# A change to a kernel

A Trainium2 kernel in raw Bass. Each change is traced through the code before it is run; then its result is given, and at the end why.

## The inputs

From the reference program:

~~~python
kernel_name = 'mk_adaln_d1_jaxref_r4_e0a3e5'
~~~

The reference program's inputs, by name, type and shape:

~~~text
L0_attn_x: float32 [8, 512, 1024]
L0_attn_w1: float32 [1024, 1024]
L0_attn_w2: float32 [1024, 1024]
L0_attn_b2: float32 [1024]
L0_attn_sparse_mask: float32 [1024, 1024]
L0_ffn_U1: float32 [1024, 256]
L0_ffn_V1: float32 [256, 5504]
L0_ffn_U2: float32 [2752, 256]
L0_ffn_V2: float32 [256, 1024]
L0_ffn_b1: float32 [5504]
L0_ffn_b2: float32 [1024]
L0_c: float32 [8, 1024]
L0_wmod: float32 [1024, 6144]
~~~

## The kernel

This version passes the check below. Parts that the changes do not touch are left out, as marked.

~~~python
from contextlib import ExitStack
import concourse.bass as bass
from concourse import mybir
F32 = mybir.dt.float32
F32R = mybir.dt.float32r
I32 = mybir.dt.int32
ACT = mybir.ActivationFunctionType
ALU = mybir.AluOpType
AX = mybir.AxisListType
P = 128
EPS = 1e-5
GATE_FLOOR = 0.25
def adaln_block(nc, x, w1, w2t, b2, mask, u1, v1, u2, v2, b1_main, b1_tail, b2f, ct, wmod, out):
    NB, TOK, D = x.shape
    FB = D // P
    TT = TOK // P
    R = u1.shape[1]
    RB = R // P
    INTER = u2.shape[0]
    IB = -(-INTER // P)
    HALF = 512
    NH = D // HALF
    width = [min(P, INTER - P * i) for i in range(IB)]
    assert width[-1] == P // 2 and TOK == HALF and IB % 2 == 0 and NB % 2 == 0 and RB == 2
    def band_cols(s):
        return max(0, P * (s - 1)), min(D, P * (s + 2))
# ... lines 27 to 34 left out
    NCOL = 4 * FB + RB
    x_tiles = x.rearrange("b (n p) d -> b p n d", p=P)
    out_tiles = out.rearrange("b (n p) d -> b n p d", p=P)
    x2_dram = nc.dram_tensor("x2_dram", [NB, TOK, D], F32, kind="Internal").ap()
    x2_store = x2_dram.rearrange("b (n p) d -> b p n d", p=P)
    x2_tiles = x2_dram.rearrange("b (n p) d -> b n p d", p=P)
    pt_dram = nc.dram_tensor("pt_dram", [NB, P, 2, RB, TOK], F32, kind="Internal").ap()
    gb_dram = nc.dram_tensor("gb_dram", [NB, 1, D], F32, kind="Internal").ap()
    with ExitStack() as ctx:
        def sem(name):
            return ctx.enter_context(nc.semaphore(name))
        def buf(scope, name, shape, dt=F32):
            return scope.enter_context(nc.sbuf_tensor(name, shape, dt))
        bank = ctx.enter_context(nc.psum_tensor("bank", [P, 8, HALF], F32))
# ... lines 49 to 111 left out
        with ExitStack() as p2a:
            raw = buf(p2a, "raw", [P, 3, RB * HALF])
        x2t = buf(p2, "x2t", [P, TT, D])
        pt = buf(p2, "pt", [P, 2, 2, RB, TOK], F32R)
        u2_hi = buf(p2, "u2_hi", [P, IB, R], F32R)
        u2_lo = buf(p2, "u2_lo", [P, IB, R], F32R)
        v2_hi = buf(p2, "v2_hi", [P, RB, D], F32R)
        v2_lo = buf(p2, "v2_lo", [P, RB, D], F32R)
        act = buf(p2, "act", [P, 2, TOK])
        act_hi = buf(p2, "act_hi", [P, 4, TOK], F32R)
        act_lo = buf(p2, "act_lo", [P, 4, TOK], F32R)
        z_hi = buf(p2, "z_hi", [P, RB, TOK], F32R)
        z_lo = buf(p2, "z_lo", [P, RB, TOK], F32R)
# ... lines 125 to 167 left out
        mv1_ready = sem("mv1_ready")
        mv2_ready = sem("mv2_ready")
        ve_ready = sem("ve_ready")
        rstd1_ready = sem("rstd1_ready")
        rstd2_ready = sem("rstd2_ready")
        n1_ready = sem("n1_ready")
        n2_ready = sem("n2_ready")
        turned = sem("turned")
        hi_ready = sem("hi_ready")
        lo_ready = sem("lo_ready")
        now1_ready = sem("now1_ready")
        now_beta_ready = sem("now_beta_ready")
        now_ga_ready = sem("now_ga_ready")
        now2_ready = sem("now2_ready")
        now_beta2_ready = sem("now_beta2_ready")
        y_done = sem("y_done")
        gelu_done = sem("gelu_done")
        g_ready = sem("g_ready")
        back_done = sem("back_done")
        x2_ready = sem("x2_ready")
        p_done = sem("p_done")
        pt_hi_ready = sem("pt_hi_ready")
        pt_lo_ready = sem("pt_lo_ready")
        pt_out = sem("pt_out")
        raw_in = [sem(f"raw_in{i}") for i in range(3)]
        w_hi_ready = sem("w_hi_ready")
        w_ready = sem("w_ready")
        pt_in = [sem("pt_in0"), sem("pt_in1")]
        gate_done = sem("gate_done")
        up_done = sem("up_done")
        silu_done = sem("silu_done")
        act_done = sem("act_done")
        act_hi_ready = sem("act_hi_ready")
        act_lo_ready = sem("act_lo_ready")
        z_step = sem("z_step")
        z_hi_ready = sem("z_hi_ready")
        z_lo_ready = sem("z_lo_ready")
        o_mm = sem("o_mm")
        ffn_sum = sem("ffn_sum")
        ffn_ready = sem("ffn_ready")
        out_ready = sem("out_ready")
        b2f_in = sem("b2f_in")
        gb_in = sem("gb_in")
        x2t_in = [sem(f"x2t_in{n}") for n in range(TT)]
        out_stored = sem("out_stored")
        NCHUNK = wmod.shape[1] // HALF
        wm_view = wmod.rearrange("(k p) n -> p k n", p=P)
        SA, CA, GA_KIND, SB, CB, GB_KIND = range(6)
        KINDS = [CA, SA, GA_KIND, CB, SB, GB_KIND]
        WM_PLACE = [0, 1] * (NCHUNK // 2 - 1) + [2, 2]
        def chunk_cols(q):
            return slice(KINDS[q // 2] * D + q % 2 * HALF, KINDS[q // 2] * D + (q % 2 + 1) * HALF)
        late_chunk = xs[:].rearrange("p n d -> p (n d)").rearrange("p (k c) -> p k c", k=FB)
        def wm_chunk(q):
            return late_chunk if WM_PLACE[q] == 2 else wm_sb[:, WM_PLACE[q]]
        def before(q):
            return [c for c in range(q) if WM_PLACE[c] == WM_PLACE[q]]
        BACK_LAG, T1_LAG = 1, 2
        def at_start(b, early=True):
            return isinstance(b, int) and b == 0 and early
        def turn1(b):
            return 0 if isinstance(b, int) and b == 0 else b * 16 - 8
        def turn2(b):
            return b * 16 + (8 if isinstance(b, int) and b == NB - 1 else 16)
        UP = INTER + width[-1]
        GROUPS = [(a, min(a + HALF, INTER)) for a in range(0, INTER, HALF)]
        v1_view = v1.rearrange("(k p) f -> p k f", p=P)
        v2_view = v2.rearrange("(k p) f -> p k f", p=P)
        pieces = []
        piece_of = {}
        for q, (a, e) in enumerate(GROUPS):
            for name, base, at in (("gate", 0, 0), ("up", INTER, UP)):
                whole = (e - a) // P * P
                spans = [(a, e, a)] if name == "gate" or whole == e - a else \
                    [(a, a + whole, a), (a + whole, e, INTER - UP)]
                pieces.append([(v1_view[:, :, base + f:base + l], P, RB, l - f, RB * (f - a),
                                v1_hi[:, :, at + to:at + to + l - f], v1_lo[:, :, at + to:at + to + l - f])
                               for f, l, to in spans])
                piece_of[name, q] = len(pieces)
            full, rest = (e - a) // P, (e - a) % P
            i0 = a // P
            parts = [(u2[a:a + full * P, :].rearrange("(i p) r -> p i r", p=P), P, full, R, 0,
                      u2_hi[:, i0:i0 + full, :], u2_lo[:, i0:i0 + full, :])]
            if rest:
                parts.append((u2[a + full * P:e, :].rearrange("(i p) r -> p i r", i=1), rest, 1, R, full * R,
                              u2_hi[0:rest, i0 + full:i0 + full + 1, :],
                              u2_lo[0:rest, i0 + full:i0 + full + 1, :]))
            pieces.append(parts)
            piece_of["u2", q] = len(pieces)
        for h in range(NH):
            pieces.append([(v2_view[:, :, h * HALF:(h + 1) * HALF], P, RB, HALF, 0,
                            v2_hi[:, :, h * HALF:(h + 1) * HALF], v2_lo[:, :, h * HALF:(h + 1) * HALF])])
        PIECES = len(pieces)
        def raw_part(slot, part):
            _, rows, blocks, n, off, _, _ = part
            return raw[0:rows, slot, off:off + blocks * n].rearrange("p (k n) -> p k n", k=blocks)
        raw_count = []
        seen = [0, 0, 0]
        for m, parts in enumerate(pieces):
            seen[m % 3] += 16 * len(parts)
            raw_count.append(seen[m % 3])
        BAND_ORDER = [6, 7] + list(range(6))
        block = ctx.enter_context(nc.Block())
        @block.sync
        def _(sp):
            sp.dma_start(c_sb[:], ct.rearrange("(k p) b -> p k b", p=P)).then_inc(const_in, 16)
            sp.dma_start(b2_sb[:], b2[:, :]).then_inc(const_in, 16)
            sp.dma_start(b1_sb[:, 0:IB - 1, :], b1_main[:, :, :]).then_inc(const_in, 16)
            sp.dma_start(b1_sb[0:width[-1], IB - 1:IB, :], b1_tail[:, :, :]).then_inc(const_in, 16)
            for k in range(FB):
                rows = slice(k * P, (k + 1) * P)
                sp.dma_start(w1_sb[:, k, :], w1[rows, :]).then_inc(w_in[k], 16)
                sp.dma_start(w2t_sb[:, k, :], w2t[rows, :]).then_inc(w_in[k], 16)
            sp.dma_start(x0[:], x_tiles[0]).then_inc(x0_in, 16)
            for half in range(2):
                k = slice(half * FB // 2, (half + 1) * FB // 2)
                sp.dma_start(mask_sb[:, k, :], mask.rearrange("(k p) t -> p k t", p=P)[:, k, :])\
                    .then_inc(mask_in[half], 16)
            def wm_load(q):
                if before(q):
                    sp.wait_ge(mod_mm, before(q)[-1] + 1)
                sp.dma_start(wm_chunk(q), wm_view[:, :, chunk_cols(q)]).then_inc(wm_in[WM_PLACE[q]], 16)
            for q in range(2):
# ... lines 291 to 298 left out
            def raw_load(m):
                if m >= 3:
                    sp.wait_ge(w_ready, m - 2)
                for part in pieces[m]:
                    sp.dma_start(raw_part(m % 3, part), part[0]).then_inc(raw_in[m % 3], 16)
            def iteration(b, has_y, has_prev, has_load, chunks=(), weights=False):
                if weights:
                    wm_load(NCHUNK - 1)
                if has_y:
                    if has_prev:
                        sp.wait_ge(x2_out, b * 32)
                    else:
                        sp.wait_ge(u1_ready, 1)
                    for half in range(2):
                        n = slice(half * TT // 2, (half + 1) * TT // 2)
                        sp.dma_start(xr[:, n, :], x_tiles[b, :, n, :]).then_inc(xr_in[half], 16)
                for q in chunks:
                    if q == NCHUNK - 2:
                        sp.wait_ge(n1_ready, NB * 4)
                    wm_load(q)
                if has_load:
                    sp.wait_ge(n1_ready, b * 4 + 8)
                    sp.dma_start(xs[:], x_tiles[b + 2]).then_inc(xs_in, 16)
                if weights:
                    sp.wait_ge(y_done, FB * NB)
                    sp.dma_start(pt[:, 0].bitcast(F32), pt_dram[0]).then_inc(pt_in[0], 16)
                    for m in range(3):
                        raw_load(m)
                if has_y:
                    sp.wait_ge(x2_ready, b * 8 + 4)
                    sp.dma_start(x2_store[b, :, 0:TT // 2, :], xr[:, 0:TT // 2, :]).then_inc(x2_out, 16)
                if has_prev:
                    sp.wait_ge(pt_lo_ready, b * 2)
                    sp.dma_start(pt_dram[b - 1], pt_st[:].bitcast(F32)).then_inc(pt_out, 16)
                if has_y:
                    sp.wait_ge(n2_ready, b * 4 + 4)
                    sp.dma_start(x2_store[b, :, TT // 2:TT, :], xr[:, TT // 2:TT, :]).then_inc(x2_out, 16)
# ... lines 336 to 354 left out
            sp.dma_start(b2f_bc[:], b2f[:, :].broadcast_to([P, D])).then_inc(b2f_in, 16)
            sp.wait_ge(w_ready, PIECES)
            def tile_in(b, n):
                sp.dma_start(x2t[:, n, :], x2_tiles[b, n]).then_inc(x2t_in[n], 16)
            def batch(b, q, last):
                if not last and not at_start(b):
                    sp.wait_ge(gate_done, b * IB)
                    sp.dma_start(pt[:, 1 - q].bitcast(F32), pt_dram[b + 1]).then_inc(pt_in[1 - q], 16)
                if not at_start(b):
                    sp.wait_ge(ffn_ready, b * 8)
                sp.dma_start(gb_bc[:], gb_dram[b].broadcast_to([P, D])).then_inc(gb_in, 16)
                for n in range(TT):
                    sp.wait_ge(out_ready, b * 8 + 2 * n + 2)
                    sp.dma_start(out_tiles[b, n], x2t[:, n, :]).then_inc(out_stored, 16)
                    if not last:
                        sp.wait_ge(out_stored, b * 64 + 16 * n + 16)
                        tile_in(b + 1, n)
# ... lines 372 to 380 left out
        def _(pe):
            def three(acc, s_hi, s_lo, m_hi, m_lo, start, stop):
                nc.tensor.matmul(acc, s_hi, m_hi, start=start, stop=False)
                nc.tensor.matmul(acc, s_hi, m_lo, start=False, stop=False)
                return nc.tensor.matmul(acc, s_lo, m_hi, start=False, stop=stop)
            def attn_product(acc, s, a, e):
                for k in range(FB):
                    last = nc.tensor.matmul(acc, w1_sb[:, k, s * P:(s + 1) * P], w2t_sb[:, k, a:e],
                                            start=(k == 0), stop=(k == FB - 1))
                return last
# ... lines 391 to 406 left out
            def mod_product(q, rows_bank):
                pe.wait_ge(wm_in[WM_PLACE[q]], 16 * len(before(q)) + 16)
                if q >= 2:
                    pe.wait_ge(mod_rows_ready, q - 1)
                for k in range(FB):
                    j = k % 4
                    last = nc.tensor.matmul(bank[32 * j:32 * j + 32, rows_bank, :], c_pad[:, k, :],
                                            wm_chunk(q)[:, k, :], start=(k < 4), stop=(k >= 4),
                                            skip_group_check=True)
                last.then_inc(mod_mm, 1)
            def mod_turn(q, turn_bank):
                pe.wait_ge(mod_rows_ready, q + 1)
                if q >= 2:
                    pe.wait_ge(mod_read, q - 1)
                for j in range(4):
                    cols = slice(j * P, (j + 1) * P)
                    last = nc.tensor.transpose(bank[:, turn_bank, cols], mod_rows[:, q % 2, cols], ident[:])
                last.then_inc(mod_turned, 1)
            def mod_pair(q):
                mod_product(q, 6)
                mod_product(q + 1, 7)
                mod_turn(q, 4)
                mod_turn(q + 1, 5)
# ... lines 430 to 437 left out
            def turn(number, k, src=nrm):
                if not (isinstance(number, int) and number < 2):
                    pe.wait_ge(lo_ready, number - 1)
                for n in range(TT):
                    last = nc.tensor.transpose(bank[:, 2 + k % 2, n * P:(n + 1) * P],
                                               src[:, n, k * P:(k + 1) * P], ident[:])
                last.then_inc(turned, 1)
# ... lines 445 to 453 left out
            def shift_product(v, acc, w_hi, w_lo, s, start, stop):
                nc.tensor.matmul(acc, sh_hi[:, v, s, :], w_hi, start=start, stop=False, skip_group_check=True)
                nc.tensor.matmul(acc, sh_hi[:, v, s, :], w_lo, start=False, stop=False, skip_group_check=True)
                return nc.tensor.matmul(acc, sh_lo[:, v, s, :], w_hi, start=False, stop=stop, skip_group_check=True)
            def attn_shift(s, a, e, start, stop):
                h = a // HALF
                return shift_product(0, bank[0:NB, 4 + h, a - h * HALF:e - h * HALF], attn_hi[:, s, a:e],
                                     attn_lo[:, s, a:e], s, start, stop)
            def by_bank(parts):
                return [(s, max(a, h * HALF), min(e, (h + 1) * HALF)) for h in range(NH) for s, a, e in parts
                        if max(a, h * HALF) < min(e, (h + 1) * HALF)]
# ... lines 465 to 471 left out
            with nc.tensor.If(dense != 0):
                pe.wait_ge(dn_lo, len(off_band))
                for part in by_bank(off_band):
                    attn_shift(*part, False, False)
# ... lines 476 to 479 left out
            def beta2_product():
                pe.wait_ge(sh_lo_ready, 2)
                pe.wait_ge(u1_ready, 1)
                for k in range(FB):
                    last = shift_product(1, bank[0:NB, 6, 0:R], u1_hi[:, k, :], u1_lo[:, k, :], k,
                                         k == 0, k == FB - 1)
                last.then_inc(beta_mm, 1)
            def beta_turn(v, turn_bank, blocks):
                pe.wait_ge(beta_rows_ready, v + 1)
                for t in range(blocks):
                    last = nc.tensor.transpose(bank[:, turn_bank, t * NB:(t + 1) * NB],
                                               beta_rows[:, t // 4, t % 4 * P:(t % 4 + 1) * P], ident[0:NB, 0:NB])
                last.then_inc(beta_turned, 1)
# ... lines 493 to 512 left out
            def turn_back(b, k):
                if not at_start(b, k < 2):
                    pe.wait_ge(x2_ready, b * 8 + k - 1)
                if k == 0:
                    pe.wait_ge(g_ready, b * 8 + 8)
                    if at_start(b):
                        pe.wait_ge(mod_read, 6)
                n = k // 2
                for j in range(4):
                    last = nc.tensor.transpose(bank[:, 4 + k % 2, j * P:(j + 1) * P],
                                               g[:, 4 * (k % 2) + j, n * P:(n + 1) * P], ident[:])
                last.then_inc(back_done, 1)
            def p_product(b, k):
                pe.wait_ge(lo_ready, turn2(b) + k + 1)
                if k == 0 and not at_start(b):
                    pe.wait_ge(pt_lo_ready, b * 2)
                for r in range(RB):
                    cols = slice(r * P, (r + 1) * P)
                    last = three(bank[:, 6 + r, :], u1_hi[:, k, cols], u1_lo[:, k, cols],
                                 h2_hi[:, k, :], h2_lo[:, k, :], k == 0, k == FB - 1)
                if k == FB - 1:
                    last.then_inc(p_done, 1)
# ... lines 535 to 602 left out
            def h_waits(b, q, i):
                if i == 0:
                    pe.wait_ge(pt_in[q], (b - q) * 8 + 16)
                if not at_start(b, i < 2):
                    pe.wait_ge(act_done, b * IB + i - 1)
            def h_part(q, i, acc, name, v_hi, v_lo):
                if i % 4 == 0 or i == IB - 1:
                    pe.wait_ge(w_ready, piece_of[name, i // 4])
                for r in range(RB):
                    last = three(acc, v_hi[:, r], v_lo[:, r], pt[:, q, 0, r, :], pt[:, q, 1, r, :],
                                 r == 0, r == RB - 1)
                return last
            def gate_product(b, q, i):
                cols = slice(i * P, i * P + P)
                h_waits(b, q, i)
                h_part(q, i, bank[:, i % 2, :], "gate", v1_hi[:, :, cols], v1_lo[:, :, cols]).then_inc(gate_done, 1)
            def up_product(b, q, i):
                cols = slice(UP + i * P, UP + i * P + P)
                h_part(q, i, bank[:, 2 + i % 2, :], "up", v1_hi[:, :, cols], v1_lo[:, :, cols]).then_inc(up_done, 1)
            def h_product(b, q, i):
                if i < IB - 1:
                    gate_product(b, q, i)
                    up_product(b, q, i)
                else:
                    h_waits(b, q, i)
                    cols = slice(i * P, i * P + P)
                    h_part(q, i, bank[:, i % 2, :], "up", v1_hi[:, :, cols], v1_lo[:, :, cols]).then_inc(gate_done, 1)
            def z_product(b, q, i):
                pe.wait_ge(act_lo_ready, b * IB + i + 1)
                if i % 4 == 0:
                    pe.wait_ge(w_ready, piece_of["u2", i // 4])
                if at_start(b, i == 0):
                    pe.wait_ge(gb_ready, 1)
                elif i == 0:
                    pe.wait_ge(z_lo_ready, b * 2)
                w = width[i]
                slot = (q * IB + i) % 4
                for r in range(RB):
                    cols = slice(r * P, (r + 1) * P)
                    last = three(bank[:, 4 + r, :], u2_hi[0:w, i, cols], u2_lo[0:w, i, cols],
                                 act_hi[0:w, slot, :], act_lo[0:w, slot, :], i == 0, i == IB - 1)
                last.then_inc(z_step, 1)
            def out_product(b):
                pe.wait_ge(z_lo_ready, b * 2 + 2)
                pe.wait_ge(w_ready, PIECES)
                if at_start(b):
                    pe.wait_ge(pt_lo_ready, 2 * NB)
                for m in range(TT * NH):
                    n, h = m // NH, m % NH
                    if not at_start(b, m < 2):
                        pe.wait_ge(ffn_sum, b * 8 + max(m - 1, 0))
                    toks, cols = slice(n * P, (n + 1) * P), slice(h * HALF, (h + 1) * HALF)
                    for r in range(RB):
                        last = three(bank[:, 6 + m % 2, :], z_hi[:, r, toks], z_lo[:, r, toks],
                                     v2_hi[:, r, cols], v2_lo[:, r, cols], r == 0, r == RB - 1)
                    last.then_inc(o_mm, 1)
            def batch(b, q, last):
                for i in range(2, IB):
                    h_product(b, q, i)
                    z_product(b, q, i - 2)
                if not last:
                    gate_product(b + 1, 1 - q, 0)
                z_product(b, q, IB - 2)
                z_product(b, q, IB - 1)
                if not last:
                    up_product(b + 1, 1 - q, 0)
                    h_product(b + 1, 1 - q, 1)
                out_product(b)
            pe.wait_ge(x2_ready, FB * NB)
            pe.wait_ge(mod_placed, NCHUNK)
            nc.tensor.transpose(bank[0:FB * NB, 4, 0:P], gb_feat[:].rearrange("p k b -> p (k b)"),
                                ident[:]).then_inc(gb_turned, 1)
            for i in range(2):
# ... lines 676 to 692 left out
        def _(ae):
            ae.wait_ge(const_in, 64)
            ae.wait_ge(zero_made, 1)
            nc.scalar.activation(c_pad[:, :, 0:NB], c_sb[:], ACT.Silu).then_inc(c_ready, 1)
            for n, s in enumerate(BAND_ORDER):
                a, e = band_cols(s)
                ae.wait_ge(masked_ready, n + 1)
                nc.scalar.activation(attn_hi[:, s, a:e], masked[:, s, a:e],
                                     ACT.Copy).then_inc(attn_hi_ready, 1)
            ae.wait_ge(flag_known, 1)
            dense = nc.scalar.value_load(dense_flag[0:1, 0:1].bitcast(I32))
            with nc.scalar.If(dense != 0):
                for n, (s, a, e) in enumerate(off_band):
                    ae.wait_ge(dn_masked, n + 1)
                    nc.scalar.activation(attn_hi[:, s, a:e], masked[:, s, a:e],
                                         ACT.Copy).then_inc(dn_hi, 1)
            def shift_hi(v):
                ae.wait_ge(mod_placed, (4, 10)[v])
                nc.scalar.activation(sh_hi[:, v], sh[:, v], ACT.Copy).then_inc(sh_hi_ready, 1)
            def hi(number, k, h_hi, scale):
                ae.wait_ge(turned, number + k + 1)
                nc.scalar.activation(h_hi[:, k, :], bank[:, 2 + k % 2, :], ACT.Copy,
                                     scale=scale[:, k:k + 1]).then_inc(hi_ready, 1)
            def gelu(b, t):
                ae.wait_ge(y_done, b * 8 + t + 1)
                nc.scalar.activation(g[:, t, :], bank[:, t % 2, :], ACT.Gelu,
                                     bias=now_beta[:, t:t + 1]).then_inc(gelu_done, 1)
            def load_now1(b):
                if not at_start(b):
                    ae.wait_ge(lo_ready, turn1(b - 1) + FB)
                    ae.wait_ge(y_done, b * 8)
                nc.scalar.activation(now1[:], table[:, b, SCALE1:SCALE1 + FB], ACT.Copy).then_inc(now1_ready, 1)
                ae.wait_ge(now1_ready, b + 1)
            def iteration(b, has_y, has_prev, has_next):
                def load_ga():
                    nc.scalar.activation(now_ga[:], table[:, b, GA:GA + FB], ACT.Copy).then_inc(now_ga_ready, 1)
                if has_y:
                    if not has_prev:
                        ae.wait_ge(table_ready, 1)
                    else:
                        ae.wait_ge(back_done, b * 8)
                    nc.scalar.activation(now_beta[:], table[:, b, BETA1:BETA1 + FB],
                                         ACT.Copy).then_inc(now_beta_ready, 1)
                    if has_prev:
                        load_ga()
                    ae.wait_ge(now_beta_ready, b + 1)
                for t in range(FB):
                    if has_y:
                        gelu(b, t)
                    if has_y and not has_prev and t == 3:
                        ae.wait_ge(mod_placed, 6)
                        load_ga()
                    if has_prev and 3 <= t <= 6:
                        if t == 3:
                            ae.wait_ge(mod_placed, 8)
                            if not at_start(b - 1):
                                ae.wait_ge(pt_lo_ready, b * 2 - 2)
                            cols = FB if at_start(b - 1) else FB + RB
                            nc.scalar.activation(now2[:, 0:cols], table[:, b - 1, SCALE2:SCALE2 + cols],
                                                 ACT.Copy).then_inc(now2_ready, 1)
                            ae.wait_ge(now2_ready, b)
                        for k in (2 * (t - 3), 2 * (t - 3) + 1):
                            hi(turn2(b - 1), k, h2_hi, now2)
                    if at_start(b - 1, t == 4):
                        shift_hi(1)
                if has_next:
                    load_now1(b + 1)
                if has_y and not has_next:
                    for m in range(EARLY[0]):
                        weight_hi(m)
                elif not has_next:
                    for m in range(*EARLY):
                        weight_hi(m)
                for step in range(FB + T1_LAG):
                    if has_next and step >= T1_LAG:
                        hi(turn1(b + 1), step - T1_LAG, h1_hi, now1)
                    if has_prev and step == FB:
                        ae.wait_ge(p_done, b)
                        if at_start(b - 1):
                            ae.wait_ge(table_ready, 2)
                            nc.scalar.activation(now2[:, FB:FB + RB], table[:, 0, BETA2:BETA2 + RB],
                                                 ACT.Copy).then_inc(now_beta2_ready, 1)
                            ae.wait_ge(now_beta2_ready, 1)
                        else:
                            ae.wait_ge(pt_out, b * 16 - 16)
                        for r in range(RB):
                            nc.scalar.activation(pt_st[:, 0, r, :], bank[:, 6 + r, :], ACT.Identity,
                                                 bias=now2[:, FB + r:FB + r + 1]).then_inc(pt_hi_ready, 1)
            def weight_hi(m):
                if m == 0:
                    ae.wait_ge(y_done, FB * NB)
                    ae.wait_ge(mod_mm, NCHUNK)
                if m == piece_of["u2", 0] - 1:
                    ae.wait_ge(x2_out, 32 * NB)
                    ae.wait_ge(turned, 2 * FB * NB)
                    ae.wait_ge(back_done, FB * NB)
                if m == piece_of["u2", len(GROUPS) - 1] - 1:
                    ae.wait_ge(p_done, NB)
                if m == PIECES - NH:
                    ae.wait_ge(pt_out, 16 * NB)
                ae.wait_ge(raw_in[m % 3], raw_count[m])
                for part in pieces[m]:
                    nc.scalar.activation(part[5], raw_part(m % 3, part), ACT.Copy).then_inc(w_hi_ready, 1)
            EARLY = (2, 5)
            ae.wait_ge(mod_placed, 2)
            load_now1(0)
            for k in range(FB):
                hi(0, k, h1_hi, now1)
            shift_hi(0)
            iteration(0, True, False, True)
            iteration(1, True, True, True)
            with ae.Fori(2, NB - 1) as b:
                iteration(b, True, True, True)
            iteration(NB - 1, True, True, False)
            iteration(NB, False, True, False)
            def silu(b, q, i):
                w = width[i]
                ae.wait_ge(gate_done, b * IB + i + 1)
                if not at_start(b, i < 2):
                    ae.wait_ge(act_lo_ready, b * IB + i - 1)
                nc.scalar.activation(act[0:w, i % 2, :], bank[0:w, i % 2, :], ACT.Silu,
                                     bias=b1_sb[0:w, i, 0:1]).then_inc(silu_done, 1)
            def act_hi_part(b, q, i):
                w = width[i]
                slot = (q * IB + i) % 4
                ae.wait_ge(act_done, b * IB + i + 1)
                if not at_start(b, i < 4):
                    ae.wait_ge(z_step, b * IB + max(i - 3, 0))
                nc.scalar.activation(act_hi[0:w, slot, :], act[0:w, i % 2, :], ACT.Copy).then_inc(act_hi_ready, 1)
            def batch(b, q, last):
                for i in range(1, IB):
                    silu(b, q, i)
                    act_hi_part(b, q, i - 1)
                    if at_start(b, EARLY[1] + i - 1 < PIECES):
                        weight_hi(EARLY[1] + i - 1)
                act_hi_part(b, q, IB - 1)
                if not last:
                    silu(b + 1, 1 - q, 0)
                ae.wait_ge(z_step, b * IB + IB)
                if not at_start(b):
                    ae.wait_ge(o_mm, b * 8)
                for r in range(RB):
                    nc.scalar.activation(z_hi[:, r, :], bank[:, 4 + r, :], ACT.Copy).then_inc(z_hi_ready, 1)
            silu(0, 0, 0)
            batch(0, 0, False)
            with ae.Fori(1, NB // 2) as i:
                batch(i * 2 - 1, 1, False)
                batch(i * 2, 0, False)
            batch(NB - 1, 1, True)
        @block.vector
        def _(dve):
            steps = [0]
            def link(ins):
                steps[0] += 1
                ins.then_inc(dve_step, 1)
                dve.wait_ge(dve_step, steps[0])
            def stats1(b, halves):
                for m in halves:
                    src = x0 if at_start(b) else xs
                    if m == 0 and at_start(b):
                        dve.wait_ge(x0_in, 16)
                    elif m == 0:
                        dve.wait_ge(xs_in, b * 16)
                    n, h = m // NH, m % NH
                    nc.vector.bn_stats(bn1[:, n, h, :], src[:, n, h * HALF:(h + 1) * HALF]).then_inc(bn_done, 1)
            def aggregate(bn, mv, n, count, ready):
                if count is not None:
                    dve.wait_ge(bn_done, count)
                    nc.vector.memset(tick[:], 0.0)
                nc.vector.bn_aggr(mv[:, n, :], bn[:, n, :, :].rearrange("p h s -> p (h s)")).then_inc(ready, 1)
            def normalise(src, mv, rstd, ready, dst=nrm):
                for n in range(TT):
                    nc.vector.tensor_scalar(dst[:, n, :], src[:, n, :], mv[:, n, 0:1], rstd[:, n:n + 1],
                                            ALU.subtract, ALU.mult).then_inc(ready, 1)
            stats1(0, range(TT * NH))
            for n in range(TT):
                aggregate(bn1, mv1, n, 8 if n == 0 else None, mv1_ready)
            dve.wait_ge(rstd1_ready, 1)
            normalise(x0, mv1, rstd1, n1_ready, x0)
            for n, (s, a, e) in enumerate(off_band):
                dve.wait_ge(mask_in[2 * s // FB], 16)
                link(nc.vector.tensor_scalar(off_junk[:, 0:e - a], mask_sb[:, s, a:e], 0.0, 0.0, ALU.not_equal,
                                             ALU.max, accum_out=off_any[:, n:n + 1]))
            nc.vector.tensor_reduce(off_max[:], off_any[:], AX.X, ALU.max).then_inc(off_known, 1)
            def mask_product(src_bank, s, a, e, ready):
                nc.vector.tensor_tensor(masked[:, s, a:e], bank[:, src_bank, 0:e - a], mask_sb[:, s, a:e],
                                        ALU.mult).then_inc(ready, 1)
            def attn_rest(s, a, e, ready):
                nc.vector.tensor_tensor(attn_lo[:, s, a:e], masked[:, s, a:e], attn_hi[:, s, a:e],
                                        ALU.subtract).then_inc(ready, 1)
            for n, s in enumerate(BAND_ORDER):
                dve.wait_ge(attn_mm, n + 1)
                mask_product(s, s, *band_cols(s), masked_ready)
            for n, s in enumerate(BAND_ORDER):
                dve.wait_ge(attn_hi_ready, n + 1)
                attn_rest(s, *band_cols(s), attn_lo_ready)
            dve.wait_ge(flag_known, 1)
            dense = nc.vector.value_load(dense_flag[0:1, 0:1].bitcast(I32))
            with nc.vector.If(dense != 0):
                dve.wait_ge(attn_lo_ready, FB)
                for n, (s, a, e) in enumerate(off_band):
                    dve.wait_ge(dn_mm, n + 1)
                    mask_product(n % 2, s, a, e, dn_masked)
                    dve.wait_ge(dn_hi, n + 1)
                    attn_rest(s, a, e, dn_lo)
            def clamp_gate(dst):
                v = mod_sum[:]
                nc.vector.tensor_scalar(gate_sign[:], v, 0.0, 2.0, ALU.is_ge, ALU.mult)
                link(nc.vector.scalar_tensor_tensor(gate_size[:], v, -1.0, v, ALU.mult, ALU.max))
                link(nc.vector.tensor_scalar(gate_big[:], gate_size[:], GATE_FLOOR, None, ALU.max))
                return nc.vector.scalar_tensor_tensor(dst, gate_sign[:], -1.0, gate_big[:], ALU.add, ALU.mult)
            def mod_copy(q, rows_bank):
                dve.wait_ge(mod_mm, q + 1)
                if q >= 2:
                    dve.wait_ge(mod_turned, q - 1)
                nc.vector.tensor_copy(mod_rows[:, q % 2, :], bank[:, rows_bank, :]).then_inc(mod_rows_ready, 1)
            def mod_place(q, turn_bank):
                kind, j0 = KINDS[q // 2], q % 2 * 4
                dve.wait_ge(mod_turned, q + 1)
                if q >= 1:
                    dve.wait_ge(mod_placed, q)
                parts = bank[:, turn_bank, :].rearrange("p (k j c) -> p k c j", k=4, j=4)[:, :, 0:NB, :]
                nc.vector.tensor_reduce(mod_sum[:], parts, AX.X, ALU.add).then_inc(mod_read, 1)
                dve.wait_ge(mod_read, q + 1)
                if kind in (SA, SB):
# ... lines 918 to 922 left out
                elif kind == GA_KIND:
                    last = clamp_gate(table[:, :, GA + j0:GA + j0 + 4].rearrange("p b j -> p j b"))
                else:
                    last = clamp_gate(gb_feat[:, j0:j0 + 4, :])
                last.then_inc(mod_placed, 1)
            def mod_pair(q):
                mod_copy(q, 6)
                mod_copy(q + 1, 7)
                mod_place(q, 4)
                mod_place(q + 1, 5)
            def shift_lo(v):
                dve.wait_ge(sh_hi_ready, v + 1)
                nc.vector.tensor_tensor(sh_lo[:, v], sh[:, v], sh_hi[:, v], ALU.subtract).then_inc(sh_lo_ready, 1)
            def beta2_rows():
                dve.wait_ge(beta_mm, 2)
                nc.vector.tensor_copy(beta_rows[:, 0, 0:R], bank[0:NB, 6, 0:R]).then_inc(beta_rows_ready, 1)
            def beta2_place():
                dve.wait_ge(beta_turned, 2)
                nc.vector.tensor_copy(table[:, :, BETA2:BETA2 + RB].rearrange("p b r -> p r b"),
                                      bank[:, 7, 0:RB * NB].rearrange("p (r b) -> p r b", r=RB))\
                    .then_inc(table_ready, 1)
            mod_pair(0)
            def lo(number, k, h_hi, h_lo, scale):
                dve.wait_ge(hi_ready, number + k + 1)
                nc.vector.scalar_tensor_tensor(h_lo[:, k, :], bank[:, 2 + k % 2, :], scale[:, k:k + 1],
                                               h_hi[:, k, :], ALU.mult, ALU.subtract).then_inc(lo_ready, 1)
            def iteration(b, has_y, has_prev, has_next):
                if at_start(b):
                    mod_pair(4)
                if has_prev:
                    dve.wait_ge(rstd2_ready, b)
                    dve.wait_ge(turned, turn2(NB - 1) if isinstance(b, int) and b == NB else turn1(b) + FB)
                    normalise(xr, mv2, rstd2, n2_ready)
                if has_y and not has_next:
# ... lines 957 to 959 left out
                if at_start(b - 1):
                    mod_copy(8, 6)
                    mod_copy(9, 7)
                for part, halves in enumerate(((0, 1, 2), (3, 4), (5, 6), (7,), ())):
                    if has_y and not has_next and part == 4:
                        mod_copy(11, 4)
                        mod_place(11, 5)
                    if has_next:
                        stats1(b + 1, halves)
                    if has_next and part == 3:
                        for n in range(TT):
                            aggregate(bn1, mv1, n, b * 16 + 16 if n == 0 else None, mv1_ready)
                    if has_prev and part < 4:
                        for k in (2 * part, 2 * part + 1):
                            lo(turn2(b - 1), k, h2_hi, h2_lo, now2)
                    if at_start(b - 1, part == 0):
                        mod_place(8, 4)
                        mod_place(9, 5)
                    elif at_start(b - 1, part == 1):
                        shift_lo(1)
                    elif at_start(b - 1, part == 2):
                        beta2_rows()
                    elif at_start(b - 1, part == 3):
                        beta2_place()
                if has_next:
                    dve.wait_ge(rstd1_ready, b + 2)
                    dve.wait_ge(turned, turn2(b - 1) + FB if has_prev else FB)
                    normalise(xs, mv1, rstd1, n1_ready)
                for step in range(FB + T1_LAG):
# ... lines 989 to 998 left out
                    if has_y and 0 <= k < FB:
                        dve.wait_ge(x2_ready, b * 8 + k + 1)
                        nc.vector.bn_stats(bn2[:, n, h, :], half).then_inc(bn_done, 1)
                        if h == 1:
                            after = b * 16 + 16 if has_next else b * 16 + 8
                            aggregate(bn2, mv2, n, after + k + 1, mv2_ready)
                    if has_prev and step == FB:
                        for r in range(RB):
                            dve.wait_ge(pt_hi_ready, b * 2 - 1 + r)
                            nc.vector.scalar_tensor_tensor(pt_st[:, 1, r, :], bank[:, 6 + r, :],
                                                           now2[:, FB + r:FB + r + 1], pt_st[:, 0, r, :],
                                                           ALU.add, ALU.subtract).then_inc(pt_lo_ready, 1)
                    if at_start(b, step == 4):
                        mod_copy(6, 6)
# ... lines 1013 to 1028 left out
            dve.wait_ge(beta_turned, 1)
            nc.vector.tensor_tensor(table[:, :, BETA1:BETA1 + FB].rearrange("p b t -> p t b"),
                                    bank[:, 2, 0:FB * NB].rearrange("p (t b) -> p t b", t=FB),
                                    b2_sb[:].unsqueeze(2).to_broadcast([P, FB, NB]), ALU.add).then_inc(table_ready, 1)
            iteration(0, True, False, True)
            iteration(1, True, True, True)
            with dve.Fori(2, NB - 1) as b:
                iteration(b, True, True, True)
            iteration(NB - 1, True, True, False)
            dve.wait_ge(gb_turned, 1)
            nc.vector.tensor_copy(gb_rows[:], bank[0:FB * NB, 4, 0:P]).then_inc(gb_ready, 1)
            iteration(NB, False, True, False)
            def multiply(b, q, i):
                w = width[i]
                if w == P:
                    up = bank[0:w, 2 + i % 2, :]
                    dve.wait_ge(up_done, b * (IB - 1) + i + 1)
                else:
                    up = bank[P - w:P, i % 2, :]
                    dve.wait_ge(gate_done, b * IB + i + 1)
                dve.wait_ge(silu_done, b * IB + i + 1)
                nc.vector.scalar_tensor_tensor(act[0:w, i % 2, :], up, b1_sb[0:w, i, 1:2],
                                               act[0:w, i % 2, :], ALU.add, ALU.mult).then_inc(act_done, 1)
            def act_lo_part(b, q, i):
                w = width[i]
                slot = (q * IB + i) % 4
                dve.wait_ge(act_hi_ready, b * IB + i + 1)
                nc.vector.tensor_tensor(act_lo[0:w, slot, :], act[0:w, i % 2, :], act_hi[0:w, slot, :],
                                        ALU.subtract).then_inc(act_lo_ready, 1)
            def batch(b, q, last):
                for i in range(2, IB):
                    multiply(b, q, i)
                    act_lo_part(b, q, i - 1)
                act_lo_part(b, q, IB - 1)
                for r in range(RB):
                    dve.wait_ge(z_hi_ready, b * 2 + r + 1)
                    nc.vector.tensor_tensor(z_lo[:, r, :], bank[:, 4 + r, :], z_hi[:, r, :],
                                            ALU.subtract).then_inc(z_lo_ready, 1)
                if not last:
                    multiply(b + 1, 1 - q, 0)
                if isinstance(b, int) and b == 0:
                    dve.wait_ge(b2f_in, 16)
                for m in range(TT * NH + 1):
                    if m < TT * NH:
                        dve.wait_ge(o_mm, b * 8 + m + 1)
                        if not at_start(b, m < 3):
                            dve.wait_ge(out_ready, b * 8 + (m - 2 if m >= 3 else (-1, 0, -2)[m]))
                        nc.vector.tensor_tensor(ffn[:, m % 3, :], bank[:, 6 + m % 2, :],
                                                b2f_bc[:, m % NH * HALF:(m % NH + 1) * HALF],
                                                ALU.add).then_inc(ffn_sum, 1)
                    if m == 1:
                        dve.wait_ge(gb_in, b * 16 + 16)
                    if m >= 1:
                        dve.wait_ge(ffn_sum, b * 8 + m)
                        slot, h = (m - 1) % 3, (m - 1) % NH
                        nc.vector.tensor_tensor(ffn[:, slot, :], ffn[:, slot, :], gb_bc[:, h * HALF:(h + 1) * HALF],
                                                ALU.mult).then_inc(ffn_ready, 1)
                    if m == 3 and not last:
                        multiply(b + 1, 1 - q, 1)
                    if m == 5 and not last:
                        act_lo_part(b + 1, 1 - q, 0)
# ... lines 1090 to 1098 left out
        def _(pool):
# ... lines 1100 to 1102 left out
            nc.gpsimd.memset(eps[:], EPS).then_inc(zero_made, 1)
            pool.wait_ge(zero_made, 4)
            nc.gpsimd.affine_select(out=ident[:], in_=ident[:], compare_op=ALU.not_equal, fill=1.0, base=0,
                                    pattern=[[-1, P]], channel_multiplier=1).then_inc(consts_made, 1)
            def rstd(mv, ve, dst, mv_ready, count, ve_count, ready):
                pool.wait_ge(mv_ready, count)
                nc.gpsimd.tensor_tensor(ve[:], mv[:, :, 1], eps[:], ALU.add).then_inc(ve_ready, 1)
                pool.wait_ge(ve_ready, ve_count)
                nc.gpsimd.tensor_tensor(dst[:], ve[:], minus_half[:], ALU.pow).then_inc(ready, 1)
            def gate(b, t):
                if t == 0:
                    pool.wait_ge(now_ga_ready, b + 1)
                pool.wait_ge(gelu_done, b * 8 + t + 1)
                nc.gpsimd.tensor_tensor(g[:, t, :], g[:, t, :], now_ga[:, t:t + 1].to_broadcast([P, TOK]),
                                        ALU.mult).then_inc(g_ready, 1)
            rstd(mv1, ve1, rstd1, mv1_ready, 4, 1, rstd1_ready)
            pool.wait_ge(off_known, 1)
            nc.gpsimd.partition_all_reduce(dense_flag[:], off_max[:], P, bass.bass_isa.ReduceOp.max)\
                .then_inc(flag_known, 1)
            pool.wait_ge(u1_in, 16)
            pool.wait_ge(attn_lo_ready, FB)
            pool.wait_ge(turned, FB)
            u1_raw = xr[:, 0:2, :].rearrange("p n d -> p (n d)").rearrange("p (k r) -> p k r", k=FB)
            nc.gpsimd.tensor_copy(u1_hi[:], u1_raw).then_inc(u1_hi_ready, 1)
            pool.wait_ge(u1_hi_ready, 1)
            nc.gpsimd.tensor_tensor(u1_lo[:], u1_raw, u1_hi[:], ALU.subtract).then_inc(u1_ready, 1)
            def weight_lo(m):
                for n, part in enumerate(pieces[m]):
                    pool.wait_ge(w_hi_ready, sum(len(p) for p in pieces[:m]) + n + 1)
                    last = nc.gpsimd.tensor_tensor(part[6], raw_part(m % 3, part), part[5], ALU.subtract)
                last.then_inc(w_ready, 1)
            def iteration(b, has_next):
                before = 3 if at_start(b) else 6
                for t in range(before):
                    gate(b, t)
                if has_next:
                    rstd(mv1, ve1, rstd1, mv1_ready, b * 4 + 8, b * 2 + 2, rstd1_ready)
                for t in range(before, FB):
                    gate(b, t)
                if not has_next:
                    weight_lo(0)
                rstd(mv2, ve2, rstd2, mv2_ready, b * 4 + 4, b * 2 + 3 if has_next else b * 2 + 2, rstd2_ready)
            iteration(0, True)
            with pool.Fori(1, NB - 1) as b:
                iteration(b, True)
            iteration(NB - 1, False)
            for m in range(1, PIECES):
                weight_lo(m)
            def residual(b):
                for m in range(TT * NH):
                    n, h = m // NH, m % NH
                    half = x2t[:, n, h * HALF:(h + 1) * HALF]
                    if h == 0:
                        pool.wait_ge(x2t_in[n], b * 16 + 16)
                    pool.wait_ge(ffn_ready, b * 8 + m + 1)
                    nc.gpsimd.tensor_tensor(half, ffn[:, m % 3, :], half, ALU.add).then_inc(out_ready, 1)
            with pool.Fori(0, NB) as b:
                residual(b)
_NAMES = ["x", "w1", "w2t", "b2", "mask", "u1", "v1", "u2", "v2", "b1_main", "b1_tail", "b2f", "ct", "wmod"]
def kernel(**inputs):
# ... lines 1163 to 1165 left out
    def get(name):
        return np.asarray(inputs["L0_" + name])
    b1 = get("ffn_b1").reshape(2, -1)
    inter = b1.shape[1]
    whole = inter // P * P
    assert whole < inter
    laid = {
# ... lines 1173 to 1178 left out
        "v1": get("ffn_V1"),
        "u2": get("ffn_U2"),
        "v2": get("ffn_V2"),
        "b1_main": b1[:, :whole].reshape(2, -1, P).transpose(2, 1, 0),
# ... lines 1183 to 1189 left out
    for name in _NAMES:
        a = np.ascontiguousarray(laid[name])
        arrays[f"in_{name}"] = a
        args.append(nc.dram_tensor(f"in_{name}", a.shape, mybir.dt.from_np(a.dtype), kind="ExternalInput").ap())
    out = nc.dram_tensor("out", laid["x"].shape, F32, kind="ExternalOutput").ap()
    adaln_block(nc, *args, out)
    result = run(nc, [arrays], core_ids=[0])
    return result.results[0]["out"]
~~~

## The check

Each version is built for the chip and then run in the instruction-level simulator with its race detector on. The run must end, and the outputs must be finite and agree with the reference within bounds. A version can fail by a data race, a semaphore race, a deadlock, NaN or inf, wrong values, a read of memory that it has not written, or a refusal by the build. The simulator fills memory that was never written with NaN and refuses most reads of bytes that still belong to an earlier tile.

## Change 1, to the kernel above

~~~diff
--- before.py
+++ after.py
@@ -192,6 +192,7 @@
         raw_in = [sem(f"raw_in{i}") for i in range(3)]
         w_hi_ready = sem("w_hi_ready")
         w_ready = sem("w_ready")
+        half_lo_ready = sem("half_lo_ready")
         pt_in = [sem("pt_in0"), sem("pt_in1")]
         gate_done = sem("gate_done")
         up_done = sem("up_done")
@@ -249,18 +250,23 @@
             parts = [(u2[a:a + full * P, :].rearrange("(i p) r -> p i r", p=P), P, full, R, 0,
                       u2_hi[:, i0:i0 + full, :], u2_lo[:, i0:i0 + full, :])]
             if rest:
-                parts.append((u2[a + full * P:e, :].rearrange("(i p) r -> p i r", i=1), rest, 1, R, full * R,
-                              u2_hi[0:rest, i0 + full:i0 + full + 1, :],
-                              u2_lo[0:rest, i0 + full:i0 + full + 1, :]))
+                for r in range(RB):
+                    cols, rows = slice(r * P, (r + 1) * P), slice(r * rest, (r + 1) * rest)
+                    parts.append((u2[a + full * P:e, cols].rearrange("(i p) r -> p i r", i=1), rows, 1, P, full * R,
+                                  u2_hi[rows, i0 + full:i0 + full + 1, cols],
+                                  u2_lo[rows, i0 + full:i0 + full + 1, cols]))
             pieces.append(parts)
             piece_of["u2", q] = len(pieces)
         for h in range(NH):
             pieces.append([(v2_view[:, :, h * HALF:(h + 1) * HALF], P, RB, HALF, 0,
                             v2_hi[:, :, h * HALF:(h + 1) * HALF], v2_lo[:, :, h * HALF:(h + 1) * HALF])])
         PIECES = len(pieces)
+        HALF_PIECE = piece_of["u2", len(GROUPS) - 1] - 1
         def raw_part(slot, part):
             _, rows, blocks, n, off, _, _ = part
-            return raw[0:rows, slot, off:off + blocks * n].rearrange("p (k n) -> p k n", k=blocks)
+            if isinstance(rows, int):
+                rows = slice(0, rows)
+            return raw[rows, slot, off:off + blocks * n].rearrange("p (k n) -> p k n", k=blocks)
         raw_count = []
         seen = [0, 0, 0]
         for m, parts in enumerate(pieces):
@@ -637,10 +643,18 @@
                     pe.wait_ge(z_lo_ready, b * 2)
                 w = width[i]
                 slot = (q * IB + i) % 4
-                for r in range(RB):
-                    cols = slice(r * P, (r + 1) * P)
-                    last = three(bank[:, 4 + r, :], u2_hi[0:w, i, cols], u2_lo[0:w, i, cols],
-                                 act_hi[0:w, slot, :], act_lo[0:w, slot, :], i == 0, i == IB - 1)
+                if w == P:
+                    for r in range(RB):
+                        cols = slice(r * P, (r + 1) * P)
+                        last = three(bank[:, 4 + r, :], u2_hi[:, i, cols], u2_lo[:, i, cols],
+                                     act_hi[:, slot, :], act_lo[:, slot, :], i == 0, False)
+                else:
+                    terms = ((u2_hi, act_hi), (u2_hi, act_lo), (u2_lo, act_hi))
+                    for t, (weight, moving) in enumerate(terms):
+                        for r in range(RB):
+                            rows = slice(r * w, (r + 1) * w)
+                            last = nc.tensor.matmul(bank[:, 4 + r, :], weight[rows, i, r * P:(r + 1) * P],
+                                                    moving[rows, slot, :], start=False, stop=t == len(terms) - 1)
                 last.then_inc(z_step, 1)
             def out_product(b):
                 pe.wait_ge(z_lo_ready, b * 2 + 2)
@@ -818,6 +832,8 @@
                 ae.wait_ge(act_done, b * IB + i + 1)
                 if not at_start(b, i < 4):
                     ae.wait_ge(z_step, b * IB + max(i - 3, 0))
+                if w < P:
+                    nc.scalar.activation(act_hi[w:P, slot, :], act[0:w, i % 2, :], ACT.Copy)
                 nc.scalar.activation(act_hi[0:w, slot, :], act[0:w, i % 2, :], ACT.Copy).then_inc(act_hi_ready, 1)
             def batch(b, q, last):
                 for i in range(1, IB):
@@ -1053,6 +1069,9 @@
                 w = width[i]
                 slot = (q * IB + i) % 4
                 dve.wait_ge(act_hi_ready, b * IB + i + 1)
+                if w < P:
+                    nc.vector.tensor_tensor(act_lo[w:P, slot, :], act[0:w, i % 2, :], act_hi[0:w, slot, :],
+                                            ALU.subtract)
                 nc.vector.tensor_tensor(act_lo[0:w, slot, :], act[0:w, i % 2, :], act_hi[0:w, slot, :],
                                         ALU.subtract).then_inc(act_lo_ready, 1)
             def batch(b, q, last):
@@ -1129,8 +1148,15 @@
             def weight_lo(m):
                 for n, part in enumerate(pieces[m]):
                     pool.wait_ge(w_hi_ready, sum(len(p) for p in pieces[:m]) + n + 1)
+                    if not isinstance(part[1], int) and part[1].start:
+                        pool.wait_ge(w_ready, m)
+                        pool.wait_ge(half_lo_ready, n)
                     last = nc.gpsimd.tensor_tensor(part[6], raw_part(m % 3, part), part[5], ALU.subtract)
+                    if m == HALF_PIECE and n < len(pieces[m]) - 1:
+                        last.then_inc(half_lo_ready, 1)
                 last.then_inc(w_ready, 1)
+                if m == HALF_PIECE:
+                    pool.wait_ge(w_ready, m + 1)
             def iteration(b, has_next):
                 before = 3 if at_start(b) else 6
                 for t in range(before):
~~~

### Trace

1. The hunks, in order.
   - A semaphore `half_lo_ready` is added.
   - The `rest` part of the last u2 piece becomes two parts: `rows` 0:64 with `cols` 0:128, and rows 64:128 with cols 128:256. `HALF_PIECE` is named, and `raw_part` accepts a slice of rows.
   - `z_product` for w = 64 becomes six matmuls over two row halves, into banks 4 and 5.
   - ScalarE gets an extra copy into `act_hi[w:P, slot, :]`.
   - VectorE gets an extra subtract into `act_lo[w:P, slot, :]`.
   - `weight_lo` on GpSimd gets waits on `w_ready` and `half_lo_ready`, and an increment of `half_lo_ready`.

2. Sizes. `width[-1] == P // 2` gives w = 64, RB = 2 and R = 256. IB is even and each group holds four blocks, so the last group has `full` = 1 or 3. The offset `full * R` is 256 or 768. The new parts occupy 128 elements from there, at most up to 896 of the 1024 in a raw slot. Both new parts use the same columns of the slot but different partitions, so neither overwrites the other.

3. Do the shapes agree? The source `u2[a + full * P:e, cols].rearrange("(i p) r -> p i r", i=1)` is [64,1,128]. `raw[rows, slot, off:off+128]` viewed with k=1 is [64,1,128], and `u2_hi[rows, i0+full:i0+full+1, cols]` is [64,1,128]. The tuple still has seven fields in the order that `raw_part`, `weight_hi` and `weight_lo` use: part[5] is hi and part[6] is lo. The shapes agree.

4. Do the DMA counts follow? The piece now has three parts. `seen[m % 3] += 16 * len(parts)` adds 48 and `raw_load` issues three DMAs of 16 each, so `ae.wait_ge(raw_in[m % 3], raw_count[m])` asks for all of them. The next load of that slot is m+3 and waits for `w_ready` ≥ m+1, so its increments cannot fill this count.

5. `weight_hi` increments `w_hi_ready` once per part. `weight_lo` waits for `sum(len(p) for p in pieces[:m]) + n + 1`, which is computed from the same list. The shift by one for the v2 pieces that follow is counted on both sides.

6. Who owned the bytes u2_hi/u2_lo[64:128, IB-1] before? They lie in the same columns of the partition as the rows 0:64 written earlier. The same waits, `p_done` at `piece_of["u2", len(GROUPS) - 1] - 1` among them, stand before the whole piece. The exact aliasing is in left-out lines, but a buffer of phase one occupying these columns is guarded by column, and block IB-2 of the same piece already writes all 128 partitions beside it. In printed lines, the waits cover reads by engines that finish whole instructions.

7. GpSimd ordering. Part 1 works on partitions 0:64 (cores 0-3), part 2 on 64:128 (cores 4-7). Could part 2's `w_ready` fire while cores 0-3 still write part 1? The Trainium skill's GPSIMD page says that consecutive Pool instructions are no barrier between cores. Here n = 2 has `part[1].start` = 64, so `pool.wait_ge(w_ready, m)` and `pool.wait_ge(half_lo_ready, 2)` stand before it. Parts 0 and 1 each increment `half_lo_ready` because n < 2. The wait is met by exactly those two, and w_ready = m+1 then means that all three have landed.

8. Can those waits deadlock? Before weight_lo(HALF_PIECE), pieces 0..m-1 have each incremented `w_ready` once, from this queue, so value m arrives. After the piece, `w_ready` ≥ m+1 is met by its own last instruction. For n = 1 the start is 0, which is falsy, and no wait is placed. `half_lo_ready` is used for one piece only, so no later round can confuse it.

9. Does the PE see these weights in time? z_product waits for `piece_of["u2", i // 4]` at i%4 == 0, that is at IB-2 (full = 1) or IB-4 (full = 3), before block IB-1. That value is HALF_PIECE+1, reached only after part 2.

10. The arithmetic. For r = 0: weight rows 0:64, cols 0:128, moving rows 0:64, bank 4. For r = 1: weight rows 64:128, cols 128:256, moving rows 64:128, bank 5. The loaded data are u2[last 64, 0:128] and u2[last 64, 128:256] in those places. The terms are hi·hi, hi·lo and lo·hi, the same three products as `three`. Each bank receives its full sum.

11. Accumulation flags. Blocks 0..IB-2 have width P, so `start` is true at i = 0 only, and stop stays False. The six last matmuls have start=False and stop on t = 2 for both r. The bits set by block 0 cover all four quadrants and 512 columns. No matmul starts another group in bank 4 or 5 in between: gate uses 0/1, up 2/3, out 6/7.

12. Do two row tiles write one bank at once? Rows 0:64 go to bank 4 only and rows 64:128 to bank 5 only, so the concurrent pair has different banks. The preceding K=128 matmuls into bank 5 use row groups including 64:128, so the half tile follows on the same rows. Start partition 64 is a legal row position, and stationary and moving operands share it.

13. `last.then_inc(z_step, 1)` sits on the r = 1 matmul, but bank 4's final write is the one before it. The Trainium skill's TensorE page states that matmuls complete in program order, even across tiles, and that a single increment on the last is sound. ScalarE's read of both banks after `z_step` ≥ b*IB+IB is ordered.

14. The ScalarE copy. It reads act[0:64, 1] (IB-1 is odd) and writes act_hi[64:128, slot]. In and out start at 0 and 64, both quadrant starts; the kernel already moves 64:128 to 0:64 in `multiply`, where `up = bank[P - w:P, ...]` feeds act[0:w]. The copy comes after `act_done` and after `z_step` ≥ b*IB+IB-4, when z_product of block IB-5, the slot's previous reader, is done (b*IB+IB-4 completed steps are blocks 0..IB-5). So no earlier reader is left.

15. The extra copy has no increment. Does anything see it unfinished? The next ScalarE instruction carries `act_hi_ready`, and the ScalarE queue is strict FIFO. VectorE waits for that, and the PE waits for `act_lo_ready` behind it. Ordered if completion follows the queue; the kernel already uses that on VectorE, where `gate_sign` is written without an increment before a linked instruction.

16. The VectorE subtract reads act[0:64] and act_hi[0:64], both starting in quadrant 0, so it is no instruction with inputs in two quadrants; the output goes to act_lo[64:128]. Its operands were written by `multiply` on VectorE and the signalled ScalarE copy; act_hi_ready came after `act_done`, so act has landed. It writes the same difference as the lower half.

17. Is `act` overwritten under the new readers? The next writer of parity 1 is silu(b+1, 1), after `act_lo_ready` ≥ (b+1)*IB, which the second subtract gives. For the next batch, act_hi_part(b+1, 0..3) waits for z_step ≥ (b+1)*IB, or more, past the six new matmuls. The first batch with IB-1 ≥ 4 also takes the z_step wait.

18. For NB-1 and q = 1 the slot is (IB+IB-1)%4 = 3, and for q = 0 it is (IB-1)%4, 3 or 1; both operands and writers use the same expression. One semaphore more should fit, judged from the names printed.

19. Weighing. No fault was found. The riskiest new access is the K = 64 float32r matmul from partition 64 reading act_hi[64:128], written without its own increment; the signalled following copy and subtract close it. The remaining doubt is a builder or race rule about row tiles or unsignalled ScalarE writes. The forecast is a pass.

Verdict before the run: it passes the check (chance of passing: 83 in 100).

### Result

The version passed the check. It also gave the right result on a Trainium2 chip.

## Why change 1 passed

A near version failed with a data race:

~~~text
RaceCondition: Serialization hazard (Pool instruction with Q7 core 4 reading SBUF partitions 64-79 then Pool instruction with Q7 core 0 reading SBUF partitions 64-79): the earlier instruction is Pool instruction #130 and engine Pool is only synchronized with Pool instructions through #126 when the current instruction issues; two Q7 cores both reading, or both writing, the same 16 SBUF partitions at the same time can corrupt data and hang the Pool engine (seen on trn2 hardware). Make the Pool engine wait for the earlier instruction's completion before it issues the current one.
Earlier instruction:
[cut]
~~~

From that version to this one:

~~~diff
--- before.py
+++ after.py
@@ -193,4 +193,5 @@
         w_hi_ready = sem("w_hi_ready")
         w_ready = sem("w_ready")
+        half_lo_ready = sem("half_lo_ready")
         pt_in = [sem("pt_in0"), sem("pt_in1")]
         gate_done = sem("gate_done")
@@ -261,4 +262,5 @@
                             v2_hi[:, :, h * HALF:(h + 1) * HALF], v2_lo[:, :, h * HALF:(h + 1) * HALF])])
         PIECES = len(pieces)
+        HALF_PIECE = piece_of["u2", len(GROUPS) - 1] - 1
         def raw_part(slot, part):
             _, rows, blocks, n, off, _, _ = part
@@ -1147,6 +1149,13 @@
                 for n, part in enumerate(pieces[m]):
                     pool.wait_ge(w_hi_ready, sum(len(p) for p in pieces[:m]) + n + 1)
+                    if not isinstance(part[1], int) and part[1].start:
+                        pool.wait_ge(w_ready, m)
+                        pool.wait_ge(half_lo_ready, n)
                     last = nc.gpsimd.tensor_tensor(part[6], raw_part(m % 3, part), part[5], ALU.subtract)
+                    if m == HALF_PIECE and n < len(pieces[m]) - 1:
+                        last.then_inc(half_lo_ready, 1)
                 last.then_inc(w_ready, 1)
+                if m == HALF_PIECE:
+                    pool.wait_ge(w_ready, m + 1)
             def iteration(b, has_next):
                 before = 3 if at_start(b) else 6
~~~

The rule comes from the message: two Q7 cores must not both read or both write the same 16 partitions at once, and the remedy it gives is a wait on the earlier Pool instruction's completion. Cores are counted from the operand's start partition. A 128-row part therefore serves partitions 64-79 with core 4, while the new part with rows 64:128 serves them with core 0.

The near version had only the `w_hi_ready` wait before each subtract. That wait orders Pool after ScalarE, not after Pool's own latest subtracts. The message names core 4 and then core 0 on 64-79, with Pool synchronised only through #126 when #130 was the earlier instruction. The pair is likely a 128-row subtract, of this piece or an earlier one, followed by the subtract that starts at 64.

Here `pool.wait_ge(w_ready, m)` covers the earlier pieces. `pool.wait_ge(half_lo_ready, n)`, with n = 2, covers parts 0 and 1 of this piece, each of which increments once. Afterwards `pool.wait_ge(w_ready, m + 1)` holds back the next piece, where core 4 would take 64-79 while core 0 might still be on them.

In the original kernel every `weight_lo` part started at partition 0, so each partition always had the same core and no wait was needed.

The trace in hindsight. The forecast was right. Steps 7 and 8 found that the waits before the last part are complete and cannot hang, and this carried the pass, but the danger was misread. Step 7 is false in "part 2 on 64:128 (cores 4-7)": counted from its start partition, its 64 rows use cores 0-3. The clash was with core 4 of a 128-row part. Step 8 tested `pool.wait_ge(w_ready, m + 1)` only for deadlock and never named what it protects. Step 19 is false in "The riskiest new access is the K = 64 float32r matmul": it was the Pool subtract starting at 64. Step 6 rested on left-out aliasing lines, and step 18 on the printed names. The pass on simulator and chip answers step 19's doubt about row tiles and unsignalled ScalarE writes for this kernel.

To carry over. When a Pool instruction gets an operand starting at another partition than its neighbours on that queue, count the Q7 cores from the start partition, and check for a completion wait both before it and before the next instruction on those partitions.
